# Shared-expert activation products moved to GpSimd for every batch, with the head-square step split into two halves

A Trainium2 kernel in raw Bass, reviewed for correctness before it was run.

## The reference

~~~python
import numpy as np
import jax
import jax.numpy as jnp
def _softmax(x, axis=-1):
    return jax.nn.softmax(x, axis=axis)
def _gelu(x):
    return jax.nn.gelu(x, approximate=True)
def _silu(x):
    return jax.nn.silu(x)
def _sigmoid(x):
    return jax.nn.sigmoid(x)
def _layernorm(x, axis=-1, eps=1e-05):
    m = jnp.mean(x, axis=axis, keepdims=True)
    v = jnp.var(x, axis=axis, keepdims=True)
    return (x - m) / jnp.sqrt(v + eps)
def _scatter_add(tgt, idx, src, axis=0):
    return tgt.at[idx].add(src)
def _segment_sum(src, seg, n):
    return jax.ops.segment_sum(src, seg, n)
kernel_name = 'mk_seq_preln_d1_jaxref_r8_6cd500'
def setup_inputs(seed: int=0):
    np.random.seed(seed)
    _w = jnp.asarray
    def _L0_attn_setup():
        import jax, jax.numpy as jnp
        import numpy as np
        import math
        E = 256
        H = 16
        HD = E // H // 2
        DEPTH = 12
        LAMBDA_INIT = 0.8 - 0.6 * math.exp(-0.3 * DEPTH)
        key = jax.random.key(seed)
        ks = jax.random.split(key, 9)
        s = 0.02
        return {'x': jax.random.normal(ks[0], (2, 256, E), jnp.float32), 'Wq': jax.random.normal(ks[1], (E, E), jnp.float32) * s, 'Wk': jax.random.normal(ks[2], (E, E), jnp.float32) * s, 'Wv': jax.random.normal(ks[3], (E, E), jnp.float32) * s, 'Wo': jax.random.normal(ks[4], (E, E), jnp.float32) * s, 'lq1': jax.random.normal(ks[5], (HD,), jnp.float32) * 0.1, 'lk1': jax.random.normal(ks[6], (HD,), jnp.float32) * 0.1, 'lq2': jax.random.normal(ks[7], (HD,), jnp.float32) * 0.1, 'lk2': jax.random.normal(ks[8], (HD,), jnp.float32) * 0.1}
    _L0_attn_in = _L0_attn_setup()
    def _L0_ffn_setup():
        import jax, jax.numpy as jnp
        import numpy as np
        HIDDEN = 256
        MOE_INTER = 128
        SHARED_INTER = 512
        N_EXPERTS = 16
        TOP_K = 2
        N_GROUP = 4
        TOPK_GROUP = 2
        NORM_TOPK_PROB = True
        ROUTED_SCALING = 1.0
        def relu2(x):
            r = jax.nn.relu(x)
            return r * r
        def _get_topk_indices(scores, e_bias):
            T, E = scores.shape
            s = scores + e_bias[None, :]
            gsz = E // N_GROUP
            group_scores = jax.lax.top_k(s.reshape(T, N_GROUP, gsz), 2)[0].sum(-1)
            group_idx = jax.lax.top_k(group_scores, TOPK_GROUP)[1]
            group_mask = jnp.zeros((T, N_GROUP), dtype=bool).at[jnp.arange(T)[:, None], group_idx].set(True)
            score_mask = jnp.repeat(group_mask, gsz, axis=1)
            masked = jnp.where(score_mask, s, 0.0)
            topk_indices = jax.lax.top_k(masked, TOP_K)[1]
            return jax.lax.stop_gradient(topk_indices)
        def _router(x_flat, router_weight, e_bias):
            logits = jnp.einsum('th,eh->te', x_flat.astype(jnp.float32), router_weight.astype(jnp.float32))
            scores = jax.nn.sigmoid(logits)
            topk_indices = _get_topk_indices(scores, e_bias)
            topk_weights = jnp.take_along_axis(scores, topk_indices, axis=1)
            if NORM_TOPK_PROB:
                topk_weights = topk_weights / (topk_weights.sum(-1, keepdims=True) + 1e-20)
            return (topk_indices, topk_weights * ROUTED_SCALING)
        key = jax.random.key(seed)
        ks = jax.random.split(key, 6)
        s = 0.02
        hidden_states = jax.random.normal(ks[0], (1, 256, HIDDEN), dtype=jnp.float32)
        router_weight = jax.random.normal(ks[1], (N_EXPERTS, HIDDEN), dtype=jnp.float32) * s
        e_bias = jnp.zeros((N_EXPERTS,), dtype=jnp.float32)
        w_up = jax.random.normal(ks[2], (N_EXPERTS, HIDDEN, MOE_INTER), dtype=jnp.float32) * s
        w_down = jax.random.normal(ks[3], (N_EXPERTS, MOE_INTER, HIDDEN), dtype=jnp.float32) * s
        shared_up = jax.random.normal(ks[4], (HIDDEN, SHARED_INTER), dtype=jnp.float32) * s
        shared_down = jax.random.normal(ks[5], (SHARED_INTER, HIDDEN), dtype=jnp.float32) * s
        return {'hidden_states': hidden_states, 'router_weight': router_weight, 'e_bias': e_bias, 'w_up': w_up, 'w_down': w_down, 'shared_up': shared_up, 'shared_down': shared_down}
    _L0_ffn_in = _L0_ffn_setup()
    _d = {'L0_attn_x': _L0_attn_in['x'], 'L0_attn_Wq': _L0_attn_in['Wq'], 'L0_attn_Wk': _L0_attn_in['Wk'], 'L0_attn_Wv': _L0_attn_in['Wv'], 'L0_attn_Wo': _L0_attn_in['Wo'], 'L0_attn_lq1': _L0_attn_in['lq1'], 'L0_attn_lk1': _L0_attn_in['lk1'], 'L0_attn_lq2': _L0_attn_in['lq2'], 'L0_attn_lk2': _L0_attn_in['lk2'], 'L0_ffn_router_weight': _L0_ffn_in['router_weight'], 'L0_ffn_e_bias': _L0_ffn_in['e_bias'], 'L0_ffn_w_up': _L0_ffn_in['w_up'], 'L0_ffn_w_down': _L0_ffn_in['w_down'], 'L0_ffn_shared_up': _L0_ffn_in['shared_up'], 'L0_ffn_shared_down': _L0_ffn_in['shared_down']}
    _x0 = _d['L0_attn_x']
    _d['L0_attn_x'] = jax.random.normal(jax.random.fold_in(jax.random.key(seed), 1), (4, 512, 256), dtype=_x0.dtype)
    del _x0
    return _d
def reference(L0_attn_x, L0_attn_Wq, L0_attn_Wk, L0_attn_Wv, L0_attn_Wo, L0_attn_lq1, L0_attn_lk1, L0_attn_lq2, L0_attn_lk2, L0_ffn_router_weight, L0_ffn_e_bias, L0_ffn_w_up, L0_ffn_w_down, L0_ffn_shared_up, L0_ffn_shared_down):
    def _L0_attn_ref(x, Wq, Wk, Wv, Wo, lq1, lk1, lq2, lk2):
        import jax, jax.numpy as jnp
        import numpy as np
        import math
        E = 256
        H = 16
        HD = E // H // 2
        DEPTH = 12
        LAMBDA_INIT = 0.8 - 0.6 * math.exp(-0.3 * DEPTH)
        b, t, e = x.shape
        scaling = HD ** (-0.5)
        q = (x @ Wq).reshape(b, t, 2 * H, HD).transpose(0, 2, 1, 3) * scaling
        k = (x @ Wk).reshape(b, t, 2 * H, HD).transpose(0, 2, 1, 3)
        v = (x @ Wv).reshape(b, t, H, 2 * HD).transpose(0, 2, 1, 3)
        scores = jnp.einsum('bhqd,bhkd->bhqk', q, k)
        causal = jnp.triu(jnp.full((t, t), -jnp.inf, dtype=jnp.float32), 1)
        aw = jax.nn.softmax((scores + causal).astype(jnp.float32), axis=-1)
        lam = jnp.exp(jnp.sum(lq1 * lk1)) - jnp.exp(jnp.sum(lq2 * lk2)) + LAMBDA_INIT
        aw = aw.reshape(b, H, 2, t, t)
        aw = aw[:, :, 0] - lam * aw[:, :, 1]
        attn = jnp.einsum('bhqk,bhkd->bhqd', aw, v)
        attn = attn * jax.lax.rsqrt(jnp.mean(attn * attn, axis=-1, keepdims=True) + 1e-05)
        attn = attn * (1.0 - LAMBDA_INIT)
        attn = attn.transpose(0, 2, 1, 3).reshape(b, t, H * 2 * HD)
        return attn @ Wo
    def _L0_ffn_ref(hidden_states, router_weight, e_bias, w_up, w_down, shared_up, shared_down):
        import jax, jax.numpy as jnp
        import numpy as np
        HIDDEN = 256
        MOE_INTER = 128
        SHARED_INTER = 512
        N_EXPERTS = 16
        TOP_K = 2
        N_GROUP = 4
        TOPK_GROUP = 2
        NORM_TOPK_PROB = True
        ROUTED_SCALING = 1.0
        def relu2(x):
            r = jax.nn.relu(x)
            return r * r
        def _get_topk_indices(scores, e_bias):
            T, E = scores.shape
            s = scores + e_bias[None, :]
            gsz = E // N_GROUP
            group_scores = jax.lax.top_k(s.reshape(T, N_GROUP, gsz), 2)[0].sum(-1)
            group_idx = jax.lax.top_k(group_scores, TOPK_GROUP)[1]
            group_mask = jnp.zeros((T, N_GROUP), dtype=bool).at[jnp.arange(T)[:, None], group_idx].set(True)
            score_mask = jnp.repeat(group_mask, gsz, axis=1)
            masked = jnp.where(score_mask, s, 0.0)
            topk_indices = jax.lax.top_k(masked, TOP_K)[1]
            return jax.lax.stop_gradient(topk_indices)
        def _router(x_flat, router_weight, e_bias):
            logits = jnp.einsum('th,eh->te', x_flat.astype(jnp.float32), router_weight.astype(jnp.float32))
            scores = jax.nn.sigmoid(logits)
            topk_indices = _get_topk_indices(scores, e_bias)
            topk_weights = jnp.take_along_axis(scores, topk_indices, axis=1)
            if NORM_TOPK_PROB:
                topk_weights = topk_weights / (topk_weights.sum(-1, keepdims=True) + 1e-20)
            return (topk_indices, topk_weights * ROUTED_SCALING)
        orig_shape = hidden_states.shape
        x = hidden_states.reshape(-1, HIDDEN)
        T = x.shape[0]
        topk_indices, topk_weights = _router(x, router_weight, e_bias)
        combine = jnp.zeros((T, N_EXPERTS), dtype=topk_weights.dtype).at[jnp.arange(T)[:, None], topk_indices].add(topk_weights)
        h1 = jnp.einsum('th,ehi->tei', x, w_up)
        a = relu2(h1) * combine[:, :, None]
        routed = jnp.einsum('tei,eih->th', a, w_down)
        shared = relu2(hidden_states @ shared_up) @ shared_down
        return routed.reshape(orig_shape) + shared
    x = L0_attn_x
    x = x + _L0_attn_ref(_layernorm(x, axis=-1), L0_attn_Wq, L0_attn_Wk, L0_attn_Wv, L0_attn_Wo, L0_attn_lq1, L0_attn_lk1, L0_attn_lq2, L0_attn_lk2)
    x = x + _L0_ffn_ref(_layernorm(x, axis=-1), L0_ffn_router_weight, L0_ffn_e_bias, L0_ffn_w_up, L0_ffn_w_down, L0_ffn_shared_up, L0_ffn_shared_down)
    return x
_drawn_inputs = setup_inputs
def setup_inputs(seed=0):
    import zlib
    import numpy as np
    out = dict(_drawn_inputs(seed))
    spreads = {'L0_ffn_e_bias': (0.0, 0.332)}
    factors = {'L0_attn_lq1': 8.0,
     'L0_attn_lk1': 8.0,
     'L0_attn_lq2': 7.392,
     'L0_attn_lk2': 6.792,
     'L0_ffn_router_weight': 4.368,
     'L0_ffn_w_up': 3.076,
     'L0_ffn_w_down': 2.812}
    for name, (base, spread) in spreads.items():
        noise = np.random.default_rng([zlib.crc32(name.encode()), seed]).standard_normal(out[name].shape)
        drawn = base * np.exp(spread * noise) if base else spread * noise
        out[name] = jnp.asarray(drawn.astype(out[name].dtype))
    for name, factor in factors.items():
        out[name] = (out[name] * factor).astype(out[name].dtype)
    return out
~~~

## The kernel before

This version passed the check below.

Parts that the change does not touch are left out, as marked.

~~~python
import math
from contextlib import ExitStack
from collections import namedtuple
import concourse.bass as bass
from concourse import mybir
F32 = mybir.dt.float32
F32R = mybir.dt.float32r
BF16 = mybir.dt.bfloat16
ALU = mybir.AluOpType
ACT = mybir.ActivationFunctionType
AX = mybir.AxisListType
P = 128
LAMBDA_INIT = 0.8 - 0.6 * math.exp(-0.3 * 12)
EPS = 1e-5
GROUPS = 4
MASKED = -2.0e38
FAR = -1.0e30
class Shapes:
    pass
class Tensors:
    pass
def named(found):
    return namedtuple("Named", sorted(found))(**found)
def allocator(nc, stack, where, block=""):
    def tensor(name, shape, dt=F32):
        where[name] = stack.enter_context(nc.sbuf_tensor(block + name, list(shape), dt))
    def banks(name, n):
        where[name] = [stack.enter_context(nc.psum_tensor(f"{block}{name}{i}", [P, 512], F32))
                                for i in range(n)]
    def sems(names):
        for name in names.split():
            where[name] = stack.enter_context(nc.semaphore(block + name))
# ... lines 33 to 43 left out
def matmul3(pe, o, w, m, start=True, stop=True):
    pe.matmul(o, w[0], m[1], start=start, stop=False)
    pe.matmul(o, w[1], m[0], start=False, stop=False)
    return pe.matmul(o, w[0], m[0], start=False, stop=stop)
def entries(buf, first, n):
    return buf[:, bass.ds(first, n), :]
def entry(buf, at):
# ... lines 51 to 64 left out
PARTS_STORED = (4 * 2 + 1) * 16
STORED_EARLY = 2
# ... lines 67 to 78 left out
STEP_LOADS = 1 + 4
def project(nc, D, K, S):
    B, T, E, TB, KC, G, HD, VD, VW = D.B, D.T, D.E, D.TB, D.KC, D.G, D.HD, D.VD, D.VW
    made = {}
    with ExitStack() as st:
# ... lines 84 to 102 left out
        w_loaded = [st.enter_context(nc.semaphore(f"w_loaded{n}")) for n in range(4)]
        x_loaded = [st.enter_context(nc.semaphore(f"x_loaded{n}")) for n in range(TB + B - 1)]
# ... lines 105 to 107 left out
        M = named(made)
        LN_STEPS = 2 * TB
        block = st.enter_context(nc.Block())
        @block.sync
        def _(sp):
            for b in range(B):
                for t in range(TB) if b == 0 else (None,):
                    tiles = slice(t, t + 1) if b == 0 else slice(b * TB, (b + 1) * TB)
                    sp.dma_start(M.x[:, tiles], S.x.rearrange("b (t p) e -> p (b t) e", p=P)[:, tiles]
                                 ).then_inc(x_loaded[t if b == 0 else TB - 1 + b], 16)
            def store(b):
                sp.wait_ge(M.ph_ready, 4 * b + 4)
# ... lines 120 to 132 left out
        def _(act):
# ... lines 134 to 137 left out
            def high(n):
                act.wait_ge(w_loaded[n], 16)
                act.copy(M.w_h[:, n] if n < 3 else K.wo_h[:, :, :], M.w_raw[:, n]).then_inc(M.w_high, 1)
            def spread(b):
                act.wait_ge(M.var_ready, b + 1)
# ... lines 143 to 149 left out
            def parts_high(b):
                for c in range(4):
                    act.wait_ge(M.qk_done, 4 * b + c + 1)
                    act.activation(entry(K.part_h, 4 * b + c), M.ps_qk[c][:, :], ACT.Copy,
                                   scale=D.SCALE if c < KC else 1.0).then_inc(M.ph_ready, 1)
            def values(b):
                act.wait_ge(M.v_done, b + 3)
                for t in range(TB):
                    act.copy(K.v_stage[:, bass.ds(b, 1), :, t, :, 0:VD].rearrange("p o g h d -> p (o g) h d"),
                             M.ps_v[t // 2][:, (t % 2) * E:(t % 2 + 1) * E].rearrange(
                                 "p (g h d) -> p g h d", g=G, d=VD)).then_inc(M.v_copied, 1)
            act.activation(M.table[:, :], K.eps_col[:, :], ACT.Sqrt).then_inc(M.table_in, 1)
            for n in range(3):
# ... lines 163 to 180 left out
        def _(pool):
# ... lines 182 to 192 left out
            def low(n):
                high_half = M.w_h[:, n] if n < 3 else K.wo_h[:, :, :]
                low_half = M.w_l[:, n] if n < 3 else K.wo_l[:, :, :]
                pool.wait_ge(M.w_high, n + 1)
                pool.tensor_tensor(low_half, M.w_raw[:, n], high_half.bitcast(F32),
# ... lines 198 to 215 left out
        def _(dve):
            def x_tile(b, t):
                return entry(M.x, b * TB + t)
            def norm(b):
                for t in range(TB):
                    if isinstance(b, int) and b == 0:
                        dve.wait_ge(x_loaded[t], 16)
                    dve.bn_stats(M.stats[:, t, :], x_tile(b, t)).then_inc(M.dve_step, 1)
                dve.wait_ge(M.dve_step, LN_STEPS * b + TB)
                stand(dve, M.passed)
                for t in range(TB):
                    dve.bn_aggr(M.mv[:, t, :], M.stats[:, t, :]).then_inc(
                        M.var_ready if t == TB - 1 else M.dve_step, 1)
                dve.wait_ge(M.std_ready, b + 1)
                dve.reciprocal(M.rstd[:, :], M.std[:, :]).then_inc(M.dve_step, 1)
                dve.wait_ge(M.dve_step, LN_STEPS * b + 2 * TB)
                dve.wait_ge(M.xT_turned, b + 1)
                for t in range(TB):
                    dve.tensor_scalar(M.xn[:, t, :], x_tile(b, t), M.mv[:, t, 0:1],
                                      M.rstd[:, t:t + 1], ALU.subtract, ALU.mult).then_inc(M.xn_ready, 1)
            def turned_low(b):
                for c in range(KC):
# ... lines 238 to 241 left out
            def parts_low(b):
                for c in range(4):
                    dve.wait_ge(M.ph_ready, 4 * b + c + 1)
                    dve.scalar_tensor_tensor(entry(K.part_l, 4 * b + c), M.ps_qk[c][:, :],
                                             D.SCALE if c < KC else 1.0,
                                             entry(K.part_h, 4 * b + c).bitcast(F32), ALU.mult,
                                             ALU.subtract).then_inc(M.pl_ready, 1)
            norm(0)
# ... lines 250 to 259 left out
            pairs = M.lam_in[:, :, :].rearrange("p (a two) d -> p a two d", two=2)
            link(dve.tensor_tensor(M.lam_pr[:, :, :], pairs[:, :, 0, :], pairs[:, :, 1, :], ALU.mult))
            dve.tensor_reduce(M.lam_sum[:, :], M.lam_pr[:, :, :], AX.X, ALU.add).then_inc(M.lam_dot, 1)
            dve.wait_ge(M.lam_exped, 1)
# ... lines 264 to 266 left out
        def _(pe):
# ... lines 268 to 288 left out
                    ins.then_inc(M.qk_done, 1)
            def values(b, j):
                pe.wait_ge(M.w_low, 3)
                pe.wait_ge(M.v_copied, 4 * b + 4)
                for t in range(TB):
                    for c in range(KC):
                        ins = matmul3(pe, M.ps_v[t // 2][:, (t % 2) * E:(t % 2 + 1) * E],
                                      [x[:, KC * j + c, t * P:(t + 1) * P] for x in (M.xT_h, M.xT_l)],
                                      [w[:, 2, c, :] for w in (M.w_h, M.w_l)],
                                      start=c == 0, stop=c == KC - 1)
                ins.then_inc(M.v_done, 1)
            def pair(b, last=False):
                for j in range(2):
                    queries_keys(b + j, j)
                    if not (last and j == 1):
                        turn(b + j + 1)
                    values(b + j, j)
            turn(0)
            with pe.Fori(0, B // 2 - 1) as r:
                pair(2 * r)
            pair(B - 2, last=True)
def mix_tensors(D, tensor):
    H = D.G * 2 * D.TB
    tensor("square", [P, H, D.VD])
    tensor("mean_sq", [P, H])
    tensor("head_std", [P, H])
    tensor("head_rstd", [P, H])
    tensor("normed", [P, D.TB, D.E])
    tensor("stats", [P, D.TB, 6])
    tensor("mv", [P, D.TB, 2])
    tensor("std", [P, D.TB])
    tensor("rstd", [P, D.TB])
def heads_T(K, low, c):
    return K.q_ring[:, 0, 2 * low + c, :]
def rows_T(K, b, low, c):
    return K.q_ring[:, bass.ds(1 + b % 2, 1), 2 * low + c, :].rearrange("p o t -> p (o t)")
def square(pool, D, K, M, b):
    heads = entries(K.attn, b * D.G, D.G).rearrange("p g (x d) -> p (g x) d", d=D.VD)
    pool.tensor_tensor(M.square[:, :, :], heads, heads, ALU.mult).then_inc(K.squared, 1)
def head_spread(act, D, K, M, b):
    act.wait_ge(K.mean_ready, b + 1)
    act.activation(M.head_std[:, :], M.mean_sq[:, :], ACT.Sqrt, bias=K.eps_col[:, 0:1],
                   scale=1.0 / D.VD).then_inc(K.head_std_ready, 1)
def heads_high(act, D, K, M, b):
    act.wait_ge(K.heads_turned, b + 1)
    for c in range(D.KC):
        act.copy(heads_T(K, 0, c), M.ps_t[c][:, :]).then_inc(K.aTh_ready, 1)
def spread(act, D, K, M, b):
    act.wait_ge(K.var_ready, b + 1)
    act.activation(M.std[:, :], M.mv[:, :, 1], ACT.Sqrt, bias=K.eps_col[:, 0:1]
                   ).then_inc(K.std_ready, 1)
def rows_high(act, D, K, M, b):
    act.wait_ge(K.rows_turned, b + 2)
    for c in range(D.KC):
        act.copy(rows_T(K, b, 0, c), M.ps_t[c][:, :]).then_inc(K.xTh_ready, 1)
def mean_square(dve, D, K, M, b):
    dve.wait_ge(K.squared, b + 1)
    dve.tensor_reduce(M.mean_sq[:, :], M.square[:, :, :], AX.X, ALU.add).then_inc(K.mean_ready, 1)
def head_scale(dve, D, K, M, b):
    link = chained(dve, K.dve_step, D.MIX_STEPS * b)
    dve.wait_ge(K.head_std_ready, b + 1)
    link(dve.reciprocal(M.head_rstd[:, :], M.head_std[:, :]))
    link(dve.tensor_scalar(M.head_rstd[:, :], M.head_rstd[:, :], 1.0 - LAMBDA_INIT, None, ALU.mult))
def norm_heads(dve, D, K, M, b):
    dve.wait_ge(K.rows_turned, b + 1)
    heads = entries(K.attn, b * D.G, D.G).rearrange("p g (t h d) -> p g t h d", t=D.TB, d=D.VD)
    scale = M.head_rstd[:, :].rearrange("p (g t h) -> p g t h", t=D.TB, h=2)
    for t in range(D.TB):
        dve.tensor_tensor(M.normed[:, t, :].rearrange("p (g h d) -> p g h d", g=D.G, d=D.VD),
                          heads[:, :, t], scale[:, :, t].unsqueeze(3).to_broadcast([P, D.G, 2, D.VD]),
                          ALU.mult).then_inc(K.heads_normed, 1)
def heads_low(dve, D, K, M, b):
    for c in range(D.KC):
        dve.wait_ge(K.aTh_ready, D.KC * b + c + 1)
        dve.tensor_tensor(heads_T(K, 1, c), M.ps_t[c][:, :], heads_T(K, 0, c).bitcast(F32),
                          ALU.subtract).then_inc(K.aTl_ready, 1)
def add_rows(dve, D, K, M, b):
    dve.wait_ge(K.x_loaded, 16 * b + 16)
    dve.wait_ge(K.projected, b + 1)
    for pair in range(2):
        rows = entries(K.x_sb, b * D.TB + 2 * pair, 2).rearrange("p t e -> p (t e)")
        dve.tensor_tensor(rows, rows, M.ps_x[pair][:, :], ALU.add).then_inc(K.dve_step, 1)
def row_stats(dve, D, K, M, b):
    base = D.MIX_STEPS * b + 2
    dve.wait_ge(K.dve_step, base + 2)
    stand(dve, M.passed)
    for t in range(D.TB):
        dve.bn_stats(M.stats[:, t, :], entry(K.x_sb, b * D.TB + t)).then_inc(K.dve_step, 1)
    dve.wait_ge(K.dve_step, base + 2 + D.TB)
    stand(dve, M.passed)
    for t in range(D.TB):
        dve.bn_aggr(M.mv[:, t, :], M.stats[:, t, :]).then_inc(
            K.var_ready if t == D.TB - 1 else K.dve_step, 1)
def norm_rows(dve, D, K, M, b):
    dve.wait_ge(K.std_ready, b + 1)
# ... lines 384 to 386 left out
    for t in range(D.TB):
        dve.tensor_scalar(M.normed[:, t, :], entry(K.x_sb, b * D.TB + t), M.mv[:, t, 0:1],
                          M.rstd[:, t:t + 1], ALU.subtract, ALU.mult).then_inc(K.rows_normed, 1)
def rows_low(dve, D, K, M, b):
    for c in range(D.KC):
# ... lines 392 to 417 left out
def attend(nc, D, K, S):
    T, TB, VD, VW, SH, ROWS, HD, STEPS = D.T, D.TB, D.VD, D.VW, D.SH, D.ROWS, D.HD, D.STEPS
    RING, E, KC, NS, NX = D.RING, D.E, D.KC, D.NS, D.NX
    ROUNDS = STEPS // RING
    made = {}
    with ExitStack() as st:
# ... lines 424 to 429 left out
        tensor("recip", [P, 2, TB, 2, 2])
        tensor("first", [P, TB, 2, VD])
        tensor("second", [P, TB, 2, VD])
        tensor("neg_max", [P, TB, SH])
        tensor("neg_max2", [P, TB, 2, SH], F32R)
        made["ps_s"] = st.enter_context(nc.psum_tensor("ps_s", [P, 2, 2, 512], F32))
# ... lines 436 to 440 left out
        weights_loaded = [st.enter_context(nc.semaphore(f"weights_loaded{j}")) for j in range(2)]
        m_loaded = [st.enter_context(nc.semaphore(f"m_loaded{j}")) for j in range(RING)]
        sems("passed pv_zeroed s_filled exp_done max_filled max_read max_step max_halves m_turned "
             "m_copied weights_high weights_low cut_done pv_stage pv_copied out_turned acc_stored recip_step recip_ready parts_ready mixed")
        M = named(made)
# ... lines 446 to 451 left out
        CHUNKS = 5
        WEIGHT_ROUNDS = NX // RING
        FILLS = [(3, [s]) for s in range(SH)] + [(2, [s]) for s in range(SH)] + [(1, [0, 1]), (1, [2, 3])] \
            + [(0, list(range(SH)))]
        NF = len(FILLS)
        block = st.enter_context(nc.Block())
        @block.sync
        def _(sp):
            def load_weights(n, j):
                sp.wait_ge(M.weights_low, n + 1)
                up, down = M.weights[:, j % 2, 0:E], M.weights[:, j % 2, E:2 * E]
                if isinstance(n, int):
                    sources = S.shared_up[:, n * P:(n + 1) * P], S.shared_down[n * P:(n + 1) * P, :]
                else:
                    e = bass.ds(n - NS, 1)
                    sources = (S.w_up[e].rearrange("o a i -> (o a) i"), S.w_down[e].rearrange("o i e -> (o i) e"))
                sp.dma_start(up.rearrange("p (c i) -> p c i", c=KC), sources[0].rearrange("(c p) i -> p c i", p=P)
# ... lines 469 to 478 left out
            def step(i, j, last=False, weights=True):
                if not (last and j > 0):
                    sp.wait_ge(M.pv_stage, 3 * i + 3)
                    load_v(sp, K, S, i + RING - 1, (j - 1) % RING)
                if not (last and j == RING - 1):
                    load_max(i + 1, (j + 1) % RING)
                if weights:
                    load_weights(i, j)
                if not last:
                    sp.wait_ge(M.s_filled, CHUNKS * i + CHUNKS)
                    load_kq(sp, D, K, S, i + RING, j)
# ... lines 490 to 507 left out
        def _(pool):
# ... lines 509 to 520 left out
            def mix(i, j):
# ... lines 522 to 524 left out
                for n, o in enumerate((M.first, M.second)):
                    pool.tensor_tensor(o[:, :, :, :], pv[:, :, :, n, 0:VD],
                                       M.recip[:, j % 2, :, :, n].unsqueeze(3).to_broadcast([P, TB, 2, VD]),
                                       ALU.mult).then_inc(M.parts_ready, 1)
                pool.wait_ge(M.parts_ready, 2 * i + 2)
                pool.tensor_tensor(entry(K.attn, i), M.first[:, :, :, :].rearrange("p t h d -> p (t h d)"),
                                   M.second[:, :, :, :].rearrange("p t h d -> p (t h d)"), ALU.add
                                   ).then_inc(M.mixed, 1)
# ... lines 533 to 616 left out
        def _(dve):
# ... lines 618 to 620 left out
            def reduce(i, j, f, first=False):
# ... lines 622 to 625 left out
                dve.tensor_reduce(M.neg_max[:, tile, heads[0]:heads[-1] + 1],
                                  M.ps_m[(NF * j + f) % 2][:, 0:len(heads) * (tile + 1) * P]
                                  .rearrange("p (s k) -> p s k", s=len(heads)),
                                  AX.X, ALU.max, negate=True).then_inc(M.max_read, 1)
            def halves(i, first=False):
                dve.wait_ge(M.max_read, NF * i + NF + 2)
                if not first:
# ... lines 633 to 638 left out
            def store(i, j):
# ... lines 640 to 650 left out
                odd = r.rearrange("p t h two -> p (t h) two")[:, :, 1]
                dve.tensor_scalar(odd, odd, K.neg_lam[:, 0:1], None, ALU.mult).then_inc(M.recip_ready, 1)
            def step(i, j, first=False, last=False):
                ahead = not (last and j >= RING - 2)
# ... lines 655 to 686 left out
        def _(pe):
# ... lines 688 to 720 left out
            def pv(i, j, stage, tiles=None):
# ... lines 722 to 725 left out
                for kb in tiles or ((0,), (1, 3), (2,))[stage]:
                    for s in range(SH):
                        u = {0: s // 2, 1: 2 + s // 2, 2: 4, 3: 2 + s // 2}[kb]
                        n, _, _, col = [c for c in chunk(u) if c[1] == s and c[2] == kb][0]
                        ins = pe.matmul(M.ps_pv[0][32 * s:32 * s + VW, kb * P:T],
                                        K.v_ring[:, j, kb, s // 2, :],
# ... lines 732 to 741 left out
            def step(i, j, first=False, last=False):
                ahead = not (last and j >= RING - 2)
                if ahead:
                    pe.wait_ge(K.kq_loaded[(j + 2) % RING], 16 * STEP_LOADS * (rounds[0] + (j + 2) // RING + 1))
# ... lines 746 to 750 left out
                more(0)
                if not first:
                    pv(i - 1, (j - 1) % RING, 2)
                more(1)
                if not (last and j == RING - 1):
                    pe.wait_ge(M.m_copied, i + 1)
                    pe.wait_ge(M.acc_stored, i + 1)
# ... lines 758 to 760 left out
                scores(i, j, 2)
                if not first:
                    if not (last and j == RING - 1):
                        pe.wait_ge(M.m_copied, i + 2)
                    pe.wait_ge(M.acc_stored, i + 1)
                    turn_out(i - 1)
                more(3)
                if last and j == 2:
                    pe.wait_ge(M.max_read, NF * STEPS + 2)
                    turn_heads(pe, D, K, M, 0)
# ... lines 771 to 780 left out
                more(9, 10)
                if last and j == 2:
                    project_heads(pe, D, K, M, 0)
            for i in range(2):
# ... lines 785 to 802 left out
def experts(nc, D, K, S):
    B, T, E, TB, KC, G, VD, NE, NX, NS = D.B, D.T, D.E, D.TB, D.KC, D.G, D.VD, D.NE, D.NX, D.NS
    GS = NE // GROUPS
    made = {}
    with ExitStack() as st:
# ... lines 808 to 834 left out
        weight_loaded = [st.enter_context(nc.semaphore(f"weight_loaded{j}")) for j in range(4)]
        sems("passed order_set rw_turned rw_high rw_low rw_zeroed "
             "logits_done logits_copied logits_turned scored comb_ready comb_turned comb_stored "
             "up_done relu_done weighted act_done high_done low_done down_done out_copied out_turned y_stored")
        M = named(made)
        def later(what, b, n, last):
            if n < NX:
                what(b, n)
            elif not last:
                what(b + 1, n - NX)
        def activate(eng, b, n):
            k = NX * b + n
            if n < NS:
                eng.wait_ge(M.relu_done, k + 1 + 2)
                eng.wait_ge(M.low_done, k + 1)
                left = M.relu[:, n % 2, :]
            else:
                eng.wait_ge(M.weighted, NE * b + n - NS + 1 + 4)
                left = M.act[:, n % 2, :]
            eng.tensor_tensor(M.act[:, n % 2, :], left, M.relu[:, n % 2, :], ALU.mult
                              ).then_inc(M.act_done, 1)
        def low(eng, b, n):
            k = NX * b + n
            eng.wait_ge(M.high_done, k + 1 + 2)
            eng.wait_ge(M.down_done, k + 1)
# ... lines 860 to 863 left out
        def _(sp):
# ... lines 865 to 878 left out
            store_comb(0)
            def batch(b, first=False, last=False):
                for e in range(NE):
                    load_weight(b, e)
                    if e == 4 and not first:
                        store_out(b - 1, 0)
                        store_out(b - 1, 1)
                if not last:
                    store_comb(b + 1)
            batch(0, first=True)
            with sp.Fori(1, B - 1) as b:
                batch(b)
            batch(B - 1, last=True)
            store_out(B - 1, 0)
            store_out(B - 1, 1)
            sp.wait_ge(M.y_stored, 16 * 2 * B + 16)
        @block.gpsimd
        def _(pool):
            pool.sem_inc(M.weighted, 4)
            pool.sem_inc(M.y_stored, 16)
            pool.sem_inc(M.comb_turned, 1)
            pool.sem_inc(M.comb_stored, 16)
            pool.sem_inc(M.relu_done, 2)
            pool.sem_inc(M.out_copied, KC)
            def weigh(b, n):
                e = n - NS
                k = NX * b + n
                pool.wait_ge(M.relu_done, k + 1 + 2)
                pool.wait_ge(weight_loaded[e % 4], 16 * ((NE // 4) * b + e // 4 + 1))
                pool.wait_ge(M.low_done, k + 1)
                pool.tensor_tensor(M.act[:, n % 2, :], M.relu[:, n % 2, :], M.weight[:, e % 4, :],
                                   ALU.mult).then_inc(M.weighted, 1)
            pool.memset(M.rw_h[:, :, :].bitcast(F32), 0.0).then_inc(M.rw_zeroed, 1)
            pool.memset(M.rw_l[:, :, :].bitcast(F32), 0.0).then_inc(M.rw_zeroed, 1)
            for e in range(NE):
                pool.memset(M.order[:, e:e + 1], float(NE - e)).then_inc(M.order_set, 1)
            def next_square(b):
                pool.wait_ge(K.mean_ready, b + 1)
                square(pool, D, K, M, b + 1)
            def shared(b):
                activate(pool, b, 0)
                for n in range(NS):
                    if n + 1 < NS:
                        activate(pool, b, n + 1)
                    low(pool, b, n)
                    if n == 1:
                        next_square(b)
            def batch(b, first=False, last=False):
                if first:
                    shared(b)
                elif not last:
                    next_square(b)
                for n in range(NS, NX):
                    weigh(b, n)
            batch(0, first=True)
            with pool.Fori(1, B - 1) as b:
                batch(b)
            batch(B - 1, last=True)
        @block.scalar
        def _(act):
            act.sem_inc(M.low_done, 2)
            act.sem_inc(M.down_done, 2)
            act.sem_inc(M.act_done, 2)
            act.sem_inc(M.out_turned, 2)
            def copy_logits(b):
                act.wait_ge(M.logits_done, b + 1)
                act.copy(M.logitsT[:, :], M.ps_x[0][0:NE, :]).then_inc(M.logits_copied, 1)
            def score(b):
                act.wait_ge(M.logits_turned, b + 1)
                act.activation(M.score[:, :, :].rearrange("p t e -> p (t e)"),
                               M.ps_x[1][:, 0:TB * NE], ACT.Sigmoid).then_inc(M.scored, 1)
            def copy_comb(b):
                act.wait_ge(M.comb_turned, b + 2)
                act.wait_ge(M.comb_stored, 16 * b + 16)
                act.copy(M.combT[:, :], M.ps_x[0][0:NE, :]).then_inc(K.comb_copied, 1)
            def relu(b, n):
                k = NX * b + n
                act.wait_ge(M.up_done, k + 1)
                act.wait_ge(M.act_done, k + 1)
                act.activation(M.relu[:, n % 2, :], M.ps_h[n % 2][:, :], ACT.Relu).then_inc(M.relu_done, 1)
            def high(b, n):
                k = NX * b + n
                act.wait_ge(M.act_done, k + 1 + 2)
                act.wait_ge(M.down_done, k + 1)
                act.copy(M.act_h[:, n % 2, :], M.act[:, n % 2, :]).then_inc(M.high_done, 1)
            def copy_out(b):
                act.wait_ge(M.down_done, NX * b + NX + 2)
                act.wait_ge(M.out_turned, 2 * b + 2)
                for c in range(KC):
# ... lines 968 to 977 left out
            def batch(b, first=False, last=False):
                for n in range(NX):
                    later(relu, b, n + 2, last)
                    later(high, b, n + 1, last)
                    if first and n == 2:
                        copy_comb(0)
                        head_spread(act, D, K, M, 1)
                    if not last:
                        if n == 1 and not first:
                            head_spread(act, D, K, M, b + 1)
                        if n == 4:
# ... lines 989 to 1005 left out
        def _(dve):
            STEPS = D.MIX_STEPS
            def over(x, n):
                return x[:, :].unsqueeze(2).to_broadcast([P, TB, n])
            def top(link, vals, n, hot):
                key = M.top_key[:, :, 0:n]
                link(dve.tensor_reduce(M.top_val[:, :], vals, AX.X, ALU.max))
                link(dve.tensor_tensor(key, vals, over(M.top_val, n), ALU.is_equal))
                link(dve.tensor_tensor(key, key, M.order[:, 0:n].unsqueeze(1).to_broadcast([P, TB, n]), ALU.mult))
                link(dve.tensor_reduce(M.top_val[:, :], key, AX.X, ALU.max))
                link(dve.tensor_tensor(hot, key, over(M.top_val, n), ALU.is_equal))
            def top_one(link, vals, n, hot):
                top(link, vals, n, hot)
                link(dve.scalar_tensor_tensor(vals, hot, FAR, vals, ALU.mult, ALU.add))
            def top_other(link, vals, n, hot, both):
                top(link, vals, n, hot)
                link(dve.tensor_tensor(both, both, hot, ALU.add))
            def route(b, part):
# ... lines 1024 to 1027 left out
                if part == 0:
# ... lines 1029 to 1037 left out
                    link(dve.tensor_copy(M.group_mask[:, :, :], M.group_score[:, :, :]))
                elif part == 1:
                    top_one(link, M.group_mask[:, :, :], GROUPS, groups[0])
                elif part == 2:
                    top_other(link, M.group_mask[:, :, :], GROUPS, groups[1], groups[0])
                    link(dve.tensor_tensor(
                        M.biased[:, :, :].rearrange("p t (g k) -> p t g k", g=GROUPS),
                        M.biased[:, :, :].rearrange("p t (g k) -> p t g k", g=GROUPS),
                        groups[0].unsqueeze(3).to_broadcast([P, TB, GROUPS, GS]), ALU.mult))
                elif part == 3:
                    top_one(link, M.biased[:, :, :], NE, chosen)
                elif part == 4:
                    top_other(link, M.biased[:, :, :], NE, other, chosen)
                else:
                    link(dve.tensor_tensor(chosen, chosen, M.score[:, :, :], ALU.mult))
                    link(dve.tensor_reduce(M.top_val[:, :], chosen, AX.X, ALU.add))
                    link(dve.tensor_scalar(M.top_val[:, :], M.top_val[:, :], 1e-20, None, ALU.add))
                    link(dve.reciprocal(M.top_val[:, :], M.top_val[:, :]))
                    dve.wait_ge(M.comb_turned, b + 1)
                    dve.tensor_tensor(M.comb[:, :, :], chosen, over(M.top_val, NE), ALU.mult
                                      ).then_inc(M.comb_ready, 1)
            def add_out(b, pair):
                dve.wait_ge(M.out_turned, 2 * b + pair + 1 + 2)
                dve.wait_ge(M.y_stored, 32 * b + 16)
                rows = entries(K.x_sb, b * TB + 2 * pair, 2)
                dve.tensor_tensor(M.y[:, pair].rearrange("p t e -> p (t e)"),
                                  rows.rearrange("p t e -> p (t e)"), M.ps_t[pair][:, :], ALU.add
                                  ).then_inc(K.y_ready, 1)
            dve.sem_inc(M.high_done, 2)
            dve.wait_ge(M.rw_high, 1)
            dve.tensor_tensor(M.rw_l[:, :, 0:NE], M.ps_x[0][:, 0:KC * NE].rearrange("p (c e) -> p c e", c=KC),
                              M.rw_h[:, :, 0:NE].bitcast(F32), ALU.subtract).then_inc(M.rw_low, 1)
            dve.wait_ge(M.order_set, NE)
            dve.wait_ge(K.router_loaded, 32)
            for part in range(6):
                route(0, part)
            def batch(b, first=False, last=False):
                for n in range(NX):
                    if not (first and n + 1 < NS):
                        later(lambda b, n: low(dve, b, n), b, n + 1, last)
                    if not (first and n + 2 < NS):
                        later(lambda b, n: activate(dve, b, n), b, n + 2, last)
                    if n in (1, 2) and not first:
                        add_out(b - 1, n - 1)
                    if not last:
                        if n == 0:
                            mean_square(dve, D, K, M, b + 1)
                        if n == 2:
                            head_scale(dve, D, K, M, b + 1)
                        if n == 3:
                            norm_heads(dve, D, K, M, b + 1)
                        if n == 4:
                            heads_low(dve, D, K, M, b + 1)
                        if n == 6:
                            add_rows(dve, D, K, M, b + 1)
                        if n == 7:
                            row_stats(dve, D, K, M, b + 1)
                        if n == 9:
                            norm_rows(dve, D, K, M, b + 1)
                        if n == 10:
                            rows_low(dve, D, K, M, b + 1)
                        if 13 <= n < 19:
                            route(b + 1, n - 13)
            batch(0, first=True)
            with dve.Fori(1, B - 1) as b:
                batch(b)
            batch(B - 1, last=True)
            add_out(B - 1, 0)
            add_out(B - 1, 1)
        @block.tensor
        def _(pe):
            def logits(b):
                pe.wait_ge(K.xTl_ready, KC * b + KC)
                pe.wait_ge(K.var_ready, b + 1)
                for c in range(KC):
                    ins = matmul3(pe, M.ps_x[0][:, :], [w[:, c, :] for w in (M.rw_h, M.rw_l)],
                                  [rows_T(K, b, low, c) for low in range(2)],
                                  start=c == 0, stop=c == KC - 1)
# ... lines 1116 to 1128 left out
            def up(b, n):
                pe.wait_ge(M.relu_done, NX * b + n + 1)
                for c in range(KC):
                    ins = matmul3(pe, M.ps_h[n % 2][:, :], [w[:, n, c * P:(c + 1) * P] for w in (K.ffn_h, K.ffn_l)],
# ... lines 1133 to 1135 left out
            def down(b, n):
                if n == 0:
                    pe.wait_ge(M.out_copied, KC * b + KC)
                pe.wait_ge(M.low_done, NX * b + n + 1 + 2)
                for c in range(KC):
                    ins = matmul3(pe, M.ps_o[c][:, :],
                                  [w[:, n, E + c * P:E + (c + 1) * P] for w in (K.ffn_h, K.ffn_l)],
                                  [a[:, n % 2, :] for a in (M.act_h, M.act_l)],
                                  start=n == 0, stop=n == NX - 1)
                ins.then_inc(M.down_done, 1)
            def turn_out(b, pair):
# ... lines 1147 to 1163 left out
            def batch(b, first=False, last=False):
                for n in range(NX):
                    later(up, b, n + 2, last)
                    if not first and n < 2:
                        turn_out(b - 1, n)
                    if first and n == 3:
                        turn_comb(0)
                    if not last:
                        if n == 4:
                            turn_heads(pe, D, K, M, b + 1)
# ... lines 1174 to 1190 left out
def layer_kernel(nc, x, wq, wk, wv, wo, lq1, lk1, lq2, lk2, router_w, e_bias, w_up, w_down,
                 shared_up, shared_down, out):
    D, S = Shapes(), Tensors()
    kept = {}
    D.B, D.T, D.E = x.shape
    D.HD = lq1.shape[0]
    D.VD = 2 * D.HD
    D.VW = D.VD + 1
    D.KC = D.E // P
    D.TB = D.T // P
# ... lines 1201 to 1203 left out
    D.STEPS = D.B * D.G
    D.NE = router_w.shape[0]
    D.NS = shared_up.shape[1] // P
    D.NX = D.NS + D.NE
    D.SCALE = D.HD ** -0.5
    assert D.KC == 2 and D.TB == 4 and D.ROWS == 32 and w_up.shape[2] == P and D.STEPS % 4 == 0 and D.NS == 4 and D.B == 4
    S.x, S.wq, S.wk, S.wv, S.wo, S.lq1, S.lk1, S.lq2, S.lk2 = x, wq, wk, wv, wo, lq1, lk1, lq2, lk2
    S.router_w, S.e_bias, S.w_up, S.w_down = router_w, e_bias, w_up, w_down
# ... lines 1212 to 1214 left out
    S.q = nc.dram_tensor("q_halves", [D.STEPS, D.SH, D.HD, 3, D.T], F32R, kind="Internal").ap()
    S.k = nc.dram_tensor("k_halves", [D.STEPS, D.SH, D.HD, 3, D.T], F32R, kind="Internal").ap()
    S.v = nc.dram_tensor("values", [D.STEPS, P, D.TB * 2 * D.VW], F32, kind="Internal").ap()
    S.comb = nc.dram_tensor("comb_rows", [D.NE, D.B * D.T], F32, kind="Internal").ap()
    with ExitStack() as ctx:
        tensor, _, _ = allocator(nc, ctx, kept)
        tensor("attn", [P, D.STEPS, D.TB * 2 * D.VD])
        tensor("ident", [P, P])
        tensor("wo_h", [P, D.KC, D.E], F32R)
        tensor("wo_l", [P, D.KC, D.E], F32R)
        tensor("ffn_h", [P, D.NX, 2 * D.E], F32R)
        tensor("ffn_l", [P, D.NX, 2 * D.E], F32R)
        tensor("eps_col", [P, 1])
        tensor("neg_lam", [P, 1])
        with ExitStack() as attention:
# ... lines 1230 to 1240 left out
            for name in ("x_loaded squared mean_ready head_std_ready dve_step heads_normed heads_turned "
                         "aTh_ready aTl_ready projected var_ready std_ready rows_normed rows_turned "
                         "xTh_ready xTl_ready y_ready comb_copied router_loaded").split():
                kept[name] = attention.enter_context(nc.semaphore("mix_" + name))
            tensor("rw_raw", [D.NE, D.E])
            tensor("bias", [P, D.NE])
            kept["parts_stored"] = attention.enter_context(nc.semaphore("parts_stored"))
            for name in ("kq_loaded", "v_loaded"):
                kept[name] = [attention.enter_context(nc.semaphore(f"{name}{j}")) for j in range(D.RING)]
            K = named(kept)
# ... lines 1251 to 1253 left out
_INS = ['L0_attn_x', 'L0_attn_Wq', 'L0_attn_Wk', 'L0_attn_Wv', 'L0_attn_Wo', 'L0_attn_lq1', 'L0_attn_lk1',
        'L0_attn_lq2', 'L0_attn_lk2', 'L0_ffn_router_weight', 'L0_ffn_e_bias', 'L0_ffn_w_up',
        'L0_ffn_w_down', 'L0_ffn_shared_up', 'L0_ffn_shared_down']
def kernel(**inputs):
# ... lines 1258 to 1263 left out
    for name in _INS:
        a = _np.ascontiguousarray(inputs[name])
        arrays[f"in_{name}_dram"] = a
        args.append(nc.dram_tensor(f"in_{name}_dram", a.shape, _mybir.dt.from_np(a.dtype), kind="ExternalInput").ap())
    shape = inputs['L0_attn_x'].shape
    out = nc.dram_tensor("out_0_dram", shape, _mybir.dt.float32, kind="ExternalOutput").ap()
    layer_kernel(nc, *args, out)
# ... lines 1271 to 1273 left out
~~~

## The change

In the expert phase, VectorE carries the routing, the low halves and the normalisations, so the four shared-expert squarings of each batch move to GpSimd, as batch 0 already had them. GpSimd first waits until the previous batch's products are all counted in `act_done`, then issues its four and goes on to the weighings. The square of the next batch's attention heads is cut into two halves placed between these products, so that neither job holds up the other for long. `squared` now counts two per batch and `mean_square` waits accordingly.

~~~diff
--- before.py
+++ after.py
@@ -321,11 +321,14 @@
 def heads_T(K, low, c):
     return K.q_ring[:, 0, 2 * low + c, :]
 def rows_T(K, b, low, c):
     return K.q_ring[:, bass.ds(1 + b % 2, 1), 2 * low + c, :].rearrange("p o t -> p (o t)")
-def square(pool, D, K, M, b):
-    heads = entries(K.attn, b * D.G, D.G).rearrange("p g (x d) -> p (g x) d", d=D.VD)
-    pool.tensor_tensor(M.square[:, :, :], heads, heads, ALU.mult).then_inc(K.squared, 1)
+def square(pool, D, K, M, b, halves=(0, 1)):
+    n = D.G // 2
+    for h in halves:
+        heads = entries(K.attn, b * D.G + h * n, n).rearrange("p g (x d) -> p (g x) d", d=D.VD)
+        x = M.square.shape[1] // 2
+        pool.tensor_tensor(M.square[:, h * x:(h + 1) * x, :], heads, heads, ALU.mult).then_inc(K.squared, 1)
 def head_spread(act, D, K, M, b):
     act.wait_ge(K.mean_ready, b + 1)
     act.activation(M.head_std[:, :], M.mean_sq[:, :], ACT.Sqrt, bias=K.eps_col[:, 0:1],
                    scale=1.0 / D.VD).then_inc(K.head_std_ready, 1)
@@ -341,9 +344,9 @@
     act.wait_ge(K.rows_turned, b + 2)
     for c in range(D.KC):
         act.copy(rows_T(K, b, 0, c), M.ps_t[c][:, :]).then_inc(K.xTh_ready, 1)
 def mean_square(dve, D, K, M, b):
-    dve.wait_ge(K.squared, b + 1)
+    dve.wait_ge(K.squared, 2 * b + 2)
     dve.tensor_reduce(M.mean_sq[:, :], M.square[:, :, :], AX.X, ALU.add).then_inc(K.mean_ready, 1)
 def head_scale(dve, D, K, M, b):
     link = chained(dve, K.dve_step, D.MIX_STEPS * b)
     dve.wait_ge(K.head_std_ready, b + 1)
@@ -911,24 +914,29 @@
             pool.memset(M.rw_h[:, :, :].bitcast(F32), 0.0).then_inc(M.rw_zeroed, 1)
             pool.memset(M.rw_l[:, :, :].bitcast(F32), 0.0).then_inc(M.rw_zeroed, 1)
             for e in range(NE):
                 pool.memset(M.order[:, e:e + 1], float(NE - e)).then_inc(M.order_set, 1)
-            def next_square(b):
+            def next_square(b, half):
                 pool.wait_ge(K.mean_ready, b + 1)
-                square(pool, D, K, M, b + 1)
+                square(pool, D, K, M, b + 1, halves=(half,))
             def shared(b):
                 activate(pool, b, 0)
                 for n in range(NS):
                     if n + 1 < NS:
                         activate(pool, b, n + 1)
                     low(pool, b, n)
-                    if n == 1:
-                        next_square(b)
+                    if n < 2:
+                        next_square(b, n)
             def batch(b, first=False, last=False):
                 if first:
                     shared(b)
-                elif not last:
-                    next_square(b)
+                else:
+                    for n in range(NS):
+                        if n < 2 and not last:
+                            next_square(b, n)
+                        if n == 0:
+                            pool.wait_ge(M.act_done, NX * b + 2)
+                        activate(pool, b, n)
                 for n in range(NS, NX):
                     weigh(b, n)
             batch(0, first=True)
             with pool.Fori(1, B - 1) as b:
@@ -1074,10 +1082,10 @@
             def batch(b, first=False, last=False):
                 for n in range(NX):
                     if not (first and n + 1 < NS):
                         later(lambda b, n: low(dve, b, n), b, n + 1, last)
-                    if not (first and n + 2 < NS):
-                        later(lambda b, n: activate(dve, b, n), b, n + 2, last)
+                    if NS <= n + 2 < NX:
+                        activate(dve, b, n + 2)
                     if n in (1, 2) and not first:
                         add_out(b - 1, n - 1)
                     if not last:
                         if n == 0:
~~~

## The check

The check is the build for the chip, then a run in the instruction-level simulator with its race detector on. The run must end, and the outputs must be finite and agree with the reference within bounds. The ways it can end:

A. it passes
B. a data race: two accesses to the same memory (SBUF, PSUM or DRAM) that nothing orders, a PSUM bank conflict among them
C. a semaphore race: a wait that different increments can meet, or an increment or clear that is not ordered with a wait and can change what the wait sees
D. deadlock or hang: instructions wait on each other for ever, whether the build finds the cycle, the simulator stops, or the run times out
E. NaN or inf turns up in an output or on the way
F. wrong values: finite, but they differ from the reference by more than the check allows
G. a read of memory that was never written or still holds another tile's data, or an access out of bounds
H. the build refuses the kernel: no space, an operand or instruction that the hardware rules do not allow, or a check of the builder such as low-precision accumulation
I. the chip stops the program with an error

## The review, before the run

Sizes: NS = 4, NE = 16, NX = 20, B = 4, KC = 2. E = 256 = G·2·VD with VD = 16, so G = 8.

**`act_done`, now fed by two engines in every batch (highest risk).** ScalarE adds 2 at the start. Each batch then adds 4 from GpSimd (n = 0..3) and 16 from VectorE: `if NS <= n + 2 < NX` gives n+2 = 4..19. That is 20 per batch, as before.

The waits name exact products: `high` needs k+3 and `relu` needs k+1. An early increment from the other engine would therefore satisfy them falsely.
- VectorE to GpSimd: `pool.wait_ge(M.act_done, NX * b + 2)` gives 22, 42 and 62. Each value is reached only when all products of the earlier batches are done, because GpSimd adds none of batch b before this wait.
- GpSimd to VectorE: `activate(b, 4)` waits for `weighted` ≥ 16b+5. That comes from `weigh(b, 4)`, issued after `activate(b, 3)` on the same queue. No semaphore separates those two, so this rests on in-order completion within GpSimd.
- The passing version already rests on the same thing. `low(pool, 0, 3)` is followed directly by `weigh(0, 4)`, and VectorE's later `low(0, 4)` increments the same `low_done`. Successive `weigh` calls also share `weighted` in this way.

**`M.act` and `M.relu`, two slots each.** `activate(b, n)` on GpSimd waits for `low_done` ≥ k+1, so low k−2 has read the slot; that low itself waited for high k−2. `relu` k overwrites its slot after product k−2. `low` on VectorE sees GpSimd's product through `act_done`, `high` on ScalarE and `high_done`. `weigh(b, 5)` rewrites slot 1 only after `low(b, 3)`. These are safe.

**`M.square` and `squared`.** Each half covers 4 entries and 32 of 64 rows, with the `(g x)` order kept, so the halves are disjoint and complete. Both callers go through `square`. Its default `halves=(0, 1)` adds 2 for batch 0, and later batches add one per half. `mean_square` waits for 2b+2, the second half of batch b. Before overwriting, `next_square(b, half)` waits for `mean_ready` ≥ b+1, which `mean_square(b)` raises after its read. Squares 1, 2 and 3 come from batches 0, 1 and 2; the last batch makes none.

**Deadlock, across a batch boundary.**
- `activate(b, 0)` needs `low(b-1, 18)` and VectorE's product 19, both at VectorE's n = 17, plus `relu(b, 0)` at ScalarE's n = 18.
- The second square half follows it and needs only the already finished `mean_square(b)`.
- `activate(b, 1)` needs `low(b-1, 19)` (n = 18), and `activate(b, 2)` needs `low(b, 0)` (n = 19), which of batch b's products needs only product 0.
- `activate(b, 3)` needs `low(b, 1)`, which VectorE issues before `mean_square(b+1)`.
- `mean_square(b+1)` needs both halves, issued before `activate(b, 1)`.
- ScalarE's `head_spread(b+1)` comes after `high(b, 2)`. It needs `mean_square(b+1)`, which does not depend on anything ScalarE issues later. No cycle appears.

In batch 0, the second half still follows `low(pool, 0, 1)`, where the whole square stood before.

**Ordering lost on VectorE.** The removed products also carried waits on `relu_done` and `low_done`. `mean_sq` is still protected by `head_scale`'s wait for `head_std_ready`. `add_out`, `route` and `norm_heads` keep their own waits. TensorE's downs still wait on lows issued by VectorE.

**Build and numerics.** GpSimd touches only SBUF here, and batch 0 already ran the same fp32 multiply on it. The wait expressions in b match existing forms. `M.square.shape[1]` needs the tensor handle to expose its shape, which handles do.

The place deserving least trust is the `activate(b, 3)` to `weigh(b, 4)` to VectorE handover of `act_done`. The remaining unknown is a left-out wait on `squared` that kept the old count.

Chances: A 0.87, B 0.02, C 0.04, D 0.03, E 0.005, F 0.01, G 0.005, H 0.015, I 0.005.

Forecast: A

## The result

The version passed the check.

## An earlier try

An earlier version of this change failed with a semaphore race:

~~~text
SemaphoreRace: Pool (I-4854) increments semaphore 210:experts_act_done from 22 to 23 and is not ordered after Activation (I-5225)'s wait for it >= 22, which can be met by DVE (I-5836) (incremented it to 22) and also by this update: on hardware the wait may pass after either.
~~~

From that version to this one:

~~~diff
--- before.py
+++ after.py
@@ -927,18 +927,20 @@
                     if n < 2:
                         next_square(b, n)
             def batch(b, first=False, last=False):
                 if first:
                     shared(b)
                 else:
                     for n in range(NS):
                         if n < 2 and not last:
                             next_square(b, n)
+                        if n == 0:
+                            pool.wait_ge(M.act_done, NX * b + 2)
                         activate(pool, b, n)
                 for n in range(NS, NX):
                     weigh(b, n)
             batch(0, first=True)
             with pool.Fori(1, B - 1) as b:
                 batch(b)
             batch(B - 1, last=True)
         @block.scalar
         def _(act):
~~~

## Which parts matter

Each of these was run through the same check:

- the change without its part at lines 345 to 345 (from `dve.wait_ge(K.squared, b + 1)`) of the kernel before: failed with a data race ("RaceCondition: Single-core race (core 0) / READ(experts_square) without proper synchronization with prior op WRITE(experts_square) which is Pool instruction #288, but this READ is only synchronized with Pool instructions through #285. / Prior Instruction I-4747 :  PL TensorTensor wait:S[mix_mean_ready]>=1 out=[dt.float32@experts_square_set:[[1024, 128], [1, 512]]] in=[dt.float32@attn_set+1024:[[4096, 128], [1, 512]], dt.float32@attn_set+1024:[[4096, 128], [1, 512]]] op=AluOpType.mult  update:S[mix_squared]++1")

## Why

**DVE to Pool handover of `act_done`.** ScalarE starts the semaphore with 2, and each batch adds 20. Pool now adds products 0 to 3, and VectorE, under `if NS <= n + 2 < NX`, adds 4 to 19. At the end of batch 0 the count is 22, and the increment to 22 belongs to VectorE's product 19.

Two waits on ScalarE need exactly that value: `high(0, 19)`, with k+1+2 = 22, and `relu(1, 1)`, with k+1 = 22 for k = 21. The tool message does not say which one it names.

Without the added line, Pool's `activate(1, 0)` waits only for the following:
- `relu_done` >= 23, which is `relu(1, 0)`. ScalarE issues it before `high(0, 19)`.
- `low_done` >= 21, which is `low(0, 18)`. VectorE issues it before its own product 19.

Neither wait orders Pool after product 19. Pool could have raised 21 to 22, and `high` would then have copied `M.act` slot 1 before product 19 was written. The earlier try stopped on this: Pool's update "from 22 to 23" is not ordered after the wait for 22, which "can be met by DVE (I-5836) (incremented it to 22) and also by this update".

The passing version differs from the earlier try only by `pool.wait_ge(M.act_done, NX * b + 2)`, giving 22, 42 and 62. Pool adds nothing of its batch before that line, so only VectorE can bring the count there. An offset of 1 in place of 2 would admit Pool one product early (not run).

**Pool to DVE handover.** VectorE's `activate(b, 4)` waits for `weighted`, raised by `weigh(b, 4)`, which follows `activate(b, 3)` on Pool's queue. That alone orders product 4 after product 3 only through in-order completion within GpSimd, since `weigh(b, 4)` itself waits for `low(b, 2)` and for `relu(b, 4)`, which waits for product 2. In batches 1 to 3, however, VectorE issues `low(b, 3)` just before `activate(b, 4)`. That low waits for `high(b, 3)`, which waits for `act_done` >= 20b+6, the count that Pool's four products give. In batch 0, before and after the change, Pool itself issues `low(0, 3)`, with the same wait, before `weigh(0, 4)`.

**`squared` and `M.square`.** Each half adds one, so batch b's second half brings the count to 2b+2, the value in `dve.wait_ge(K.squared, 2 * b + 2)`. The run without that part raced.

In its message the write reads `attn` at offset 1024. An entry has 128 elements and a batch has 8 entries, so this is batch 1's first half, [1, 512] long. It matches `next_square(0, 0)`, which waits for `mean_ready` >= 1. With the old wait, the batch 1 mean needs only 2, and batch 0's two halves already give that. The message does not print the reader's trip; the counts point to `mean_square(1)`.

In the other direction, `pool.wait_ge(K.mean_ready, b + 1)` holds both halves until the earlier mean has been taken from `M.square`. Removing it was not run.

**Slots.** Pool's products keep `eng.wait_ge(M.low_done, k + 1)`. After the initial 2, this means low k−2 has finished with the `M.act` slot. `relu` still waits for product k−2.

**Deadlock.** The new wait comes after the first square half and before Pool's first product. Product 19 of the batch before needs only Pool work issued in that earlier batch. `mean_square(b+1)` needs the second half, which in batches 1 and 2 sits after product 0 and before product 1, and in batch 0 after `low(pool, 0, 1)`. The run ended.

**Not settled.** No timing is shown, so it is open whether moving the products helps, or whether halving the square was needed. Whole squares with the moved products were not run.

## On a chip

Neighbouring products on Pool share one count: `activate(b, 3)` does not wait for product 2's signal, while `high(b, 2)` waits for `act_done` >= 20b+5, so the kernel assumes that product 2 signals before product 3. The Trainium skill's "GPSIMD Engine Reference" says an instruction completes when all eight cores are done, but that consecutive Pool instructions are no barrier between cores; each core starts the next instruction as soon as it finishes its share of the one before, so in-order signalling is a fair inference and not a measured fact here. No chip run is shown.

## The review in hindsight

The forecast was right. The deciding step was the reading that "The waits name exact products" and that "an early increment from the other engine would therefore satisfy them falsely". That is the failure of the earlier try, and the review closed it with `pool.wait_ge(M.act_done, NX * b + 2)` and the values 22, 42 and 62. Its count for `squared`, the second half of batch b at 2b+2, is the part whose removal raced.

One small weakness lies in where it placed least trust, the handover from `activate(b, 3)` to `weigh(b, 4)`. It said that this rests on in-order completion within GpSimd. For the wait on `weighted` alone that is so, but in batches 1 to 3 VectorE issues `low(b, 3)` before `activate(b, 4)`, and that low's wait on `high_done` reaches back through `high(b, 3)` to product 3 in `act_done`. In batch 0 Pool's own `low(0, 3)` does the same before `weigh(0, 4)`. Semaphores therefore already order this handover. The direction that was new, VectorE back to Pool at each batch boundary, is where the earlier try failed.

## What to carry to other kernels

When work moves between engines that increment one counting semaphore, find every wait whose value falls at the handover. Check that the new incrementer cannot add before the old one's last increment; waits on other semaphores may order it only after an earlier product. A wait on the counter itself, at the old engine's final value, cured it here. When one instruction becomes two that each increment, rescale every wait on that semaphore, since an old threshold can be met too early, here by the previous round's increments.
